# A change to a kernel

A Trainium2 kernel in raw Bass. Each change is traced through the code before it is run; then its result is given, and at the end why.

## The inputs

From the reference program:

~~~python
kernel_name = 'mk_cond_resid_d2_seqx_r2_c5e634'
_drawn_inputs = setup_inputs
def setup_inputs(seed: int=0):
    np.random.seed(seed)
    _w = jnp.asarray
    def _rec_inputs():
        import jax
        import jax.numpy as jnp
        _rk = jax.random.key(seed)
        x = -7.109e-05 + 0.9999 * jax.random.normal(jax.random.fold_in(_rk, 1), (128, 128, 1024), jnp.float32)
        _lenS = 128 - jax.random.randint(jax.random.fold_in(_rk, 7), (128,), 0, max(1, 128 // 4) + 1, jnp.int32)
        _lenS2 = 128 - jax.random.randint(jax.random.fold_in(_rk, 8), (128,), 0, max(1, 128 // 4) + 1, jnp.int32)
        itok_B_1_198 = jax.random.randint(jax.random.fold_in(_rk, 11), (128,), 1, 199, jnp.int32)
        itok_B_0_7 = jax.random.randint(jax.random.fold_in(_rk, 12), (128,), 0, 8, jnp.int32)
        fside_8xS_0 = -0.00162727 + 0.0609077 * jax.random.normal(jax.random.fold_in(_rk, 13), (8, 128), jnp.float32)
        return (x, itok_B_1_198, itok_B_0_7, fside_8xS_0)
    x, itok_B_1_198, itok_B_0_7, fside_8xS_0 = _rec_inputs()
    def _L0_cond_setup():
        import jax, jax.numpy as jnp
        import numpy as np
        B, C, T = (128, 128, 1024)
        S, D = (200, 128)
        key = jax.random.key(seed)
        k1, k2, k3 = jax.random.split(key, 3)
        x = jax.random.normal(k1, (B, C, T), dtype=jnp.float32)
        conditions = jax.random.randint(k2, (B,), 0, S, dtype=jnp.int64)
        weights = jax.random.normal(k3, (S, C, D), dtype=jnp.float32) / jnp.sqrt(jnp.float32(C))
        return {'x': x, 'conditions': conditions, 'weights': weights}
    _L0_cond_all = _L0_cond_setup()
    _L0_cond_in = {k: v for k, v in _L0_cond_all.items() if k in ('weights',)}
    del _L0_cond_all
    def _L1_cond_setup():
        import jax, jax.numpy as jnp
        import numpy as np
        B, C, T = (64, 128, 1024)
        D, N = (128, 8)
        key = jax.random.key(seed)
        k_x, k_s, k_w, k_b = jax.random.split(key, 4)
        scale = 1.0 / np.sqrt(C)
        x = jax.random.normal(k_x, (B, C, T), dtype=jnp.float32)
        subjects = jax.random.randint(k_s, (B,), 0, N, dtype=jnp.int64)
        weights = jax.random.normal(k_w, (N, C, D), dtype=jnp.float32) * scale
        bias = jax.random.normal(k_b, (N, D), dtype=jnp.float32) * scale
        return {'x': x, 'subjects': subjects, 'weights': weights, 'bias': bias}
    _L1_cond_all = _L1_cond_setup()
    _L1_cond_in = {k: v for k, v in _L1_cond_all.items() if k in ('weights',)}
    del _L1_cond_all
    return {'x': x, 'itok_B_1_198': itok_B_1_198, 'itok_B_0_7': itok_B_0_7, 'fside_8xS_0': fside_8xS_0, 'L0_cond_weights': _L0_cond_in['weights'], 'L1_cond_weights': _L1_cond_in['weights']}
def setup_inputs(seed=0):
    import zlib
    import numpy as np
    out = dict(_drawn_inputs(seed))
    spreads = {}
    factors = {}
    for name, (base, spread) in spreads.items():
        noise = np.random.default_rng([zlib.crc32(name.encode()), seed]).standard_normal(out[name].shape)
        drawn = base * np.exp(spread * noise) if base else spread * noise
        out[name] = jnp.asarray(drawn.astype(out[name].dtype))
    for name, factor in factors.items():
        out[name] = (out[name] * factor).astype(out[name].dtype)
    return out
~~~

## The kernel

This version passes the check below.

~~~python
from contextlib import ExitStack
import concourse.bass as bass
from concourse import mybir
F32 = mybir.dt.float32
I32 = mybir.dt.int32
ALU = mybir.AluOpType
ACT = mybir.ActivationFunctionType
def conditioned_residual_kernel(nc, x, cond, w0_t, w1_bias, out):
    NQ, C, QB, T = x.shape
    B = NQ * QB
    N0, _, D = w0_t.shape
    N1 = w1_bias.shape[1]
    assert C == D == 128
    PAIR = 2
    RING = 8
    QUAD = QB // PAIR
    QUADS = RING // QUAD
    PAIRS = B // PAIR
    ROUNDS = PAIRS // RING
    LAST = RING - 1
    ROUND_B = RING * PAIR
    HALF = T // 2
    MB = 2
    YB = 2
    AHEAD = QUADS - 1
    BY_PAIR = 2
    assert PAIRS % RING == 0 and HALF <= 512 and RING % MB == 0 and ROUND_B % YB == 0
    with ExitStack() as ctx:
        def sb(name, shape, dt=F32):
            return ctx.enter_context(nc.sbuf_tensor(name, shape, dt))
        def sem(name):
            return ctx.enter_context(nc.semaphore(name))
        xy = sb("xy", [C, RING, PAIR, T])
        w0_home = sb("w0_home", [C, B, D])
        w0_pick = sb("w0_pick", [C, RING, PAIR, D])
        j_all = sb("j_all", [C, N1, D + 1])
        j_pick = sb("j_pick", [C, RING, PAIR, D + 1])
        m_sb = sb("m_sb", [C, RING, PAIR, D])
        eye = sb("eye", [C, D])
        load_words = sb("load_words", [1, B, 2], I32)
        cond_words = sb("cond_words", [1, 2, B], I32)
        pick_words = sb("pick_words", [1, B, 2], I32)
        cond0_row = sb("cond0_row", [1, B])
        cond0_col = sb("cond0_col", [B, 1])
        ones = sb("ones", [1, B])
        batch_less_b = sb("batch_less_b", [B, B])
        same = sb("same", [B, B])
        same_batch = sb("same_batch", [B, B])
        home_less_b = sb("home_less_b", [B, 1])
        y_ps = ctx.enter_context(nc.psum_tensor("y_ps", [D, YB, 2, HALF], F32))
        m_ps = ctx.enter_context(nc.psum_tensor("m_ps", [C, MB, 512], F32))
        home_ps = ctx.enter_context(nc.psum_tensor("home_ps", [1, 512], F32))
        cond0_ps = ctx.enter_context(nc.psum_tensor("cond0_ps", [B, 512], F32))
        cond_loaded = sem("cond_loaded")
        ones_ready = sem("ones_ready")
        cond0_row_ready = sem("cond0_row_ready")
        cond0_spread = sem("cond0_spread")
        batch_counted = sem("batch_counted")
        home_step = sem("home_step")
        home_turned = sem("home_turned")
        home_ready = sem("home_ready")
        w1_loaded = sem("w1_loaded")
        pair_loaded = [sem(f"pair_loaded{s}") for s in range(QUAD)]
        x_loaded = [sem(f"x_loaded{q}") for q in range(QUADS)]
        w0_loaded = [sem(f"w0_loaded{s}") for s in range(RING)]
        stored = [sem(f"stored{q}") for q in range(QUADS)]
        last_x_loaded = [sem(f"last_x_loaded{n}") for n in range(2 * PAIR)]
        last_stored = sem("last_stored")
        eye_cleared = sem("eye_cleared")
        eye_ready = sem("eye_ready")
        j_ready = sem("j_ready")
        picked = sem("picked")
        product_ready = sem("product_ready")
        m_ready = [sem(f"m_ready{s}") for s in range(MB)]
        y_ready = sem("y_ready")
        left_out = [sem(f"left_out{s}") for s in range(YB)]
        right_out = [sem(f"right_out{s}") for s in range(YB)]
        def half(h):
            return slice(h * HALF, (h + 1) * HALF)
        def slots(q):
            return xy[:, q * QUAD:(q + 1) * QUAD, :, :].rearrange("c s k t -> c (s k t)")
        def quad_of(t, r, q):
            return t[bass.ds(r * QUADS + q, 1), :, :, :].rearrange("n c k t -> (n c) (k t)")
        def pair_of(t, n, s):
            return t[n, :, (s % QUAD) * PAIR:(s % QUAD + 1) * PAIR, :].rearrange("c k t -> c (k t)")
        def stored_once(r, q):
            return r * 16 + (16 if q < BY_PAIR else 0)
        block = ctx.enter_context(nc.Block())
        @block.sync
        def _(sp):
            def words_of(words):
                return nc.values_load_multi_w_load_instructions(
                    words, engines=(mybir.EngineType.SP,),
                    skip_runtime_bounds_check_because="each word is checked against its own range below")[1]
            def load_one(b, s, i, needed):
                sp.dma_start(w0_home[:, bass.ds(b, 1), :].rearrange("k b c -> k (b c)"),
                             w0_t[bass.ds(nc.s_assert_within(i, 0, N0 - 1), 1), :, :].rearrange("n k c -> (n k) c"),
                             cond=needed).then_inc(w0_loaded[s], 16)
            def load_w0_first(s):
                words = words_of(cond_words[0:1, 0, s * PAIR:(s + 1) * PAIR])
                for k in range(PAIR):
                    load_one(s * PAIR + k, s, words[k], None)
            def load_w0(r, s):
                sp.wait_ge(w0_loaded[s], r * (PAIR * 16))
                b = r * ROUND_B + s * PAIR
                words = words_of(load_words[0:1, bass.ds(b, PAIR), :].rearrange("o b f -> o (b f)"))
                for k in range(PAIR):
                    load_one(b + k, s, words[2 * k], nc.s_assert_within(words[2 * k + 1], 0, 1))
            def load_quad(r, q):
                sp.dma_start(slots(q), quad_of(x, r, q)).then_inc(x_loaded[q], 16)
            def load_pair(n, s, loaded):
                sp.dma_start(xy[:, s, :, :].rearrange("c k t -> c (k t)"), pair_of(x, n, s)).then_inc(loaded, 16)
            def wait_out(r, s):
                for k in range(PAIR):
                    b = s * PAIR + k
                    sp.wait_ge(left_out[b % YB], r * (ROUND_B // YB) + (b // YB + 1))
                    sp.wait_ge(right_out[b % YB], r * (ROUND_B // YB) + (b // YB + 1))
            def store_quad(r, q):
                wait_out(r, q * QUAD + QUAD - 1)
                sp.dma_start(quad_of(out, r, q), slots(q)).then_inc(stored[q], 16)
            def store_pair(r, s):
                wait_out(r, s)
                sp.dma_start(pair_of(out, r * QUADS + s // QUAD, s), xy[:, s, :, :].rearrange("c k t -> c (k t)"))\
                  .then_inc(stored[s // QUAD], 16)
            def load_quad_again(r, q):
                sp.wait_ge(stored[q], stored_once(r, q))
                load_quad(r, q)
            def load_w0_of(r, q):
                for s in range(q * QUAD, (q + 1) * QUAD):
                    load_w0(r, s)
            sp.dma_start(j_all[:].rearrange("c n d -> c (n d)"), w1_bias.rearrange("c n d -> c (n d)"))\
              .then_inc(w1_loaded, 16)
            for s in range(QUAD):
                load_pair(0, s, pair_loaded[s])
            sp.wait_ge(cond_loaded, 16)
            for q in range(QUADS):
                for s in range(q * QUAD, (q + 1) * QUAD):
                    load_w0_first(s)
                if q < QUADS - 1:
                    load_quad(0, q + 1)
            sp.wait_ge(home_ready, 4)
            load_w0_of(1, 0)
            for s in range(QUAD + 1):
                store_pair(0, s)
            load_quad_again(1, 0)
            load_w0_of(1, 1)
            store_pair(0, QUAD + 1)
            with sp.Fori(1, ROUNDS - 1) as r:
                for q in range(1, QUADS + 1):
                    now = (r, q) if q < QUADS else (r + 1, 0)
                    after = (r, q + 1) if q + 1 < QUADS else (r + 1, q + 1 - QUADS)
                    load_w0_of(*after)
                    store_quad(*((r, q - AHEAD) if q >= AHEAD else (r - 1, q - AHEAD + QUADS)))
                    load_quad_again(*now)
            for q in range(1, QUADS):
                if q < QUADS - 1:
                    load_w0_of(ROUNDS - 1, q + 1)
                store_quad(*((ROUNDS - 1, q - AHEAD) if q >= AHEAD else (ROUNDS - 2, q - AHEAD + QUADS)))
                if q < QUADS - 1:
                    load_quad_again(ROUNDS - 1, q)
            sp.wait_ge(stored[QUADS - 1], stored_once(ROUNDS - 1, QUADS - 1))
            load_pair(NQ - 1, LAST - 1, x_loaded[QUADS - 1])
            for k in range(PAIR):
                for h in range(2):
                    sp.dma_start(xy[:, LAST, k, half(h)], x[NQ - 1, :, QB - PAIR + k, half(h)])\
                      .then_inc(last_x_loaded[2 * k + h], 16)
            for q in range(1, QUADS - 1):
                store_quad(ROUNDS - 1, q)
            store_pair(ROUNDS - 1, LAST - 1)
            for k in range(PAIR):
                b = LAST * PAIR + k
                sp.wait_ge(left_out[b % YB], (ROUNDS - 1) * (ROUND_B // YB) + b // YB + 1)
                sp.dma_start(out[NQ - 1, :, QB - PAIR + k, half(0)], xy[:, LAST, k, half(0)]).then_inc(last_stored, 16)
            sp.wait_ge(last_stored, 2 * PAIR * 16)
        @block.gpsimd
        def _(pool):
            def pick(r, s):
                pool.wait_ge(w0_loaded[s], r * (PAIR * 16) + PAIR * 16)
                _, words = nc.values_load_multi_w_load_instructions(
                    pick_words[0:1, bass.ds(r * ROUND_B + s * PAIR, PAIR), :].rearrange("o b f -> o (b f)"),
                    engines=(mybir.EngineType.Pool,),
                    skip_runtime_bounds_check_because="each word is checked against its own range below")
                for k in range(PAIR):
                    home = nc.s_assert_within(words[2 * k], 0, B - 1)
                    i = nc.s_assert_within(words[2 * k + 1], 0, N1 - 1)
                    nc.gpsimd.tensor_copy(w0_pick[:, s, k, :],
                                          w0_home[:, bass.ds(home, 1), :].rearrange("k b c -> k (b c)"))
                    last = nc.gpsimd.tensor_copy(
                        j_pick[:, s, k, :], j_all[:, bass.ds(i, 1), :].rearrange("c n d -> c (n d)"))
                last.then_inc(picked, 1)
            def pick_first(s):
                _, words = nc.values_load_multi_w_load_instructions(
                    cond_words[0:1, 1, s * PAIR:(s + 1) * PAIR], engines=(mybir.EngineType.Pool,),
                    skip_runtime_bounds_check_because="each word is checked against its own range below")
                for k in range(PAIR):
                    i = nc.s_assert_within(words[k], 0, N1 - 1)
                    last = nc.gpsimd.tensor_copy(
                        j_pick[:, s, k, :], j_all[:, bass.ds(i, 1), :].rearrange("c n d -> c (n d)"))
                last.then_inc(picked, 1)
            nc.gpsimd.memset(ones[:], 1.0).then_inc(ones_ready, 1)
            nc.gpsimd.memset(eye[:], 0.0).then_inc(eye_cleared, 1)
            pool.wait_ge(eye_cleared, 1)
            nc.gpsimd.affine_select(out=eye[:], in_=eye[:], compare_op=ALU.not_equal, fill=1.0, base=0,
                                    pattern=[[-1, D]], channel_multiplier=1).then_inc(eye_ready, 1)
            nc.gpsimd.iota(batch_less_b[:], pattern=[[1, B]], base=-B, channel_multiplier=0,
                           allow_small_or_imprecise_dtypes=True).then_inc(batch_counted, 1)
            pool.wait_ge(cond_loaded, 16)
            pool.wait_ge(j_ready, 1)
            for s in range(RING):
                pick_first(s)
            pool.wait_ge(home_ready, 4)
            with pool.Fori(1, ROUNDS) as r:
                for s in range(RING):
                    pool.wait_ge(stored[s // QUAD], stored_once(r, s // QUAD))
                    pick(r, s)
        @block.tensor
        def _(pe):
            def product(r, s, first=False):
                pe.wait_ge(picked, r * RING + (s + 1))
                if first:
                    pe.wait_ge(w0_loaded[s], PAIR * 16)
                if not first or s >= MB:
                    pe.wait_ge(m_ready[s % MB], r * (RING // MB) + s // MB)
                for k in range(PAIR):
                    w0_of_k = w0_home[:, s * PAIR + k, :] if first else w0_pick[:, s, k, :]
                    last = nc.tensor.matmul(m_ps[:, s % MB, k * D:(k + 1) * D], w0_of_k,
                                            j_pick[:, s, k, 0:D], start=True, stop=True)
                last.then_inc(product_ready, 1)
            def results(r, s, k, first=False, last=False):
                b = s * PAIR + k
                if k == 0:
                    if first and s < QUAD:
                        pe.wait_ge(pair_loaded[s], 16)
                    elif not last:
                        pe.wait_ge(x_loaded[s // QUAD], r * 16 + (16 if s >= QUAD else 0))
                    pe.wait_ge(m_ready[s % MB], r * (RING // MB) + (s // MB + 1))
                for h in range(2):
                    if last:
                        pe.wait_ge(last_x_loaded[2 * k + h], 16)
                    if not first or b >= YB:
                        pe.wait_ge((left_out, right_out)[h][b % YB], r * (ROUND_B // YB) + b // YB)
                    nc.tensor.matmul(y_ps[:, b % YB, h, :], m_sb[:, s, k, :], xy[:, s, k, half(h)],
                                     start=True, stop=True).then_inc(y_ready, 1)
            pe.wait_ge(ones_ready, 1)
            pe.wait_ge(cond0_row_ready, 1)
            nc.tensor.matmul(cond0_ps[:, 0:B], ones[:], cond0_row[:], start=True, stop=True)
            nc.tensor.matmul(cond0_ps[:, B:B + 1], cond0_row[:], ones[0:1, 0:1], start=True, stop=True)\
              .then_inc(cond0_spread, 1)
            product(0, 0, first=True)
            pe.wait_ge(eye_ready, 1)
            pe.wait_ge(home_step, 4)
            nc.tensor.matmul(home_ps[0:1, 0:B], home_less_b[:], eye[:], start=True, stop=True)\
              .then_inc(home_turned, 1)
            for s in range(1, RING):
                results(0, s - 1, 0, first=True)
                product(0, s, first=True)
                results(0, s - 1, 1, first=True)
            with pe.Fori(1, ROUNDS) as r:
                results(r - 1, LAST, 0)
                product(r, 0)
                results(r - 1, LAST, 1)
                for s in range(1, RING):
                    results(r, s - 1, 0)
                    product(r, s)
                    results(r, s - 1, 1)
            for k in range(PAIR):
                results(ROUNDS - 1, LAST, k, last=True)
        @block.vector
        def _(dve):
            dve.wait_ge(cond_loaded, 16)
            nc.vector.tensor_copy(cond0_row[:], cond_words[:, 0, :]).then_inc(cond0_row_ready, 1)
            dve.wait_ge(w1_loaded, 16)
            dve.wait_ge(eye_ready, 1)
            nc.vector.tensor_tensor(j_all[:, :, 0:D], j_all[:, :, 0:D],
                                    eye[:].rearrange("c (o d) -> c o d", o=1).to_broadcast([C, N1, D]), ALU.add)\
              .then_inc(j_ready, 1)
            dve.wait_ge(cond0_spread, 1)
            nc.vector.tensor_copy(cond0_col[:], cond0_ps[:, B:B + 1]).then_inc(home_step, 1)
            dve.wait_ge(home_step, 1)
            nc.vector.tensor_scalar(same[:], cond0_ps[:, 0:B], cond0_col[:], None, ALU.is_equal).then_inc(home_step, 1)
            dve.wait_ge(home_step, 2)
            dve.wait_ge(batch_counted, 1)
            nc.vector.tensor_tensor(same_batch[:], same[:], batch_less_b[:], ALU.mult).then_inc(home_step, 1)
            dve.wait_ge(home_step, 3)
            nc.vector.tensor_reduce(home_less_b[:], same_batch[:], mybir.AxisListType.X, ALU.min)\
              .then_inc(home_step, 1)
            nc.vector.tensor_copy(load_words[:, :, 0], cond_words[:, 0, :]).then_inc(home_ready, 1)
            nc.vector.tensor_copy(pick_words[:, :, 1], cond_words[:, 1, :]).then_inc(home_ready, 1)
            dve.wait_ge(home_turned, 1)
            nc.vector.tensor_tensor(load_words[:, :, 1], home_ps[0:1, 0:B], batch_less_b[0:1, :], ALU.is_equal)\
              .then_inc(home_ready, 1)
            nc.vector.tensor_scalar(pick_words[:, :, 0], home_ps[0:1, 0:B], float(B), None, ALU.add)\
              .then_inc(home_ready, 1)
            def sum_m(r, s):
                dve.wait_ge(picked, r * RING + (s + 1))
                dve.wait_ge(product_ready, r * RING + (s + 1))
                nc.vector.tensor_tensor(m_sb[:, s, :, :],
                                        m_ps[:, s % MB, 0:PAIR * D].rearrange("c (k d) -> c k d", k=PAIR),
                                        j_pick[:, s, :, 0:D], ALU.add).then_inc(m_ready[s % MB], 1)
            def left(r, s, k):
                b = s * PAIR + k
                dve.wait_ge(y_ready, r * (2 * ROUND_B) + (2 * b + 1))
                nc.vector.tensor_scalar(xy[:, s, k, half(0)], y_ps[:, b % YB, 0, :], j_pick[:, s, k, D:D + 1], None,
                                        ALU.add).then_inc(left_out[b % YB], 1)
            sum_m(0, 0)
            with dve.Fori(0, ROUNDS - 1) as r:
                for s in range(RING):
                    left(r, s, 0)
                    sum_m(*((r, s + 1) if s < LAST else (r + 1, 0)))
                    left(r, s, 1)
            for s in range(RING):
                left(ROUNDS - 1, s, 0)
                if s < LAST:
                    sum_m(ROUNDS - 1, s + 1)
                left(ROUNDS - 1, s, 1)
        @block.scalar
        def _(act):
            def right(r, s, k):
                b = s * PAIR + k
                if k == 0:
                    act.wait_ge(picked, r * RING + (s + 1))
                act.wait_ge(y_ready, r * (2 * ROUND_B) + (2 * b + 2))
                nc.scalar.activation(xy[:, s, k, half(1)], y_ps[:, b % YB, 1, :], ACT.Identity,
                                     bias=j_pick[:, s, k, D:D + 1]).then_inc(right_out[b % YB], 1)
            act.dma_start(cond_words[:].rearrange("o f b -> o (f b)"), cond).then_inc(cond_loaded, 16)
            with act.Fori(0, ROUNDS - 1) as r:
                for s in range(RING):
                    for k in range(PAIR):
                        right(r, s, k)
            for s in range(RING - 1):
                for k in range(PAIR):
                    right(ROUNDS - 1, s, k)
            for k in range(PAIR):
                b = LAST * PAIR + k
                right(ROUNDS - 1, LAST, k)
                act.wait_ge(right_out[b % YB], (ROUNDS - 1) * (ROUND_B // YB) + b // YB + 1)
                act.dma_start(out[NQ - 1, :, QB - PAIR + k, half(1)], xy[:, LAST, k, half(1)]).then_inc(last_stored, 16)
            for q in range(QUADS):
                act.wait_ge(stored[q], stored_once(ROUNDS, q))
def kernel(x, itok_B_1_198, itok_B_0_7, fside_8xS_0, L0_cond_weights, L1_cond_weights):
    import numpy as np
    import concourse.bacc as bacc
    from concourse.bass_utils import run_bass_kernel_spmd
    nc = bacc.Bacc("TRN2", target_bir_lowering=False, num_devices=1)
    x = np.asarray(x)
    B, C, T = x.shape
    QB = 4
    x_quads = np.ascontiguousarray(x.reshape(B // QB, QB, C, T).transpose(0, 2, 1, 3))
    arrays = {
        "x": x_quads,
        "cond": np.concatenate([np.asarray(itok_B_1_198), np.asarray(itok_B_0_7)]).reshape(1, -1),
        "w0_t": np.ascontiguousarray(np.asarray(L0_cond_weights).transpose(0, 2, 1)),
        "w1_bias": np.concatenate([np.asarray(L1_cond_weights).transpose(1, 0, 2),
                                   np.asarray(fside_8xS_0).T[:, :, None]], axis=2),
    }
    aps = [nc.dram_tensor(name, a.shape, mybir.dt.from_np(a.dtype), kind="ExternalInput").ap()
           for name, a in arrays.items()]
    out = nc.dram_tensor("out", x_quads.shape, mybir.dt.from_np(x.dtype), kind="ExternalOutput").ap()
    conditioned_residual_kernel(nc, *aps, out)
    result = run_bass_kernel_spmd(nc, [arrays], core_ids=[0])
    return np.ascontiguousarray(result.results[0]["out"].transpose(0, 2, 1, 3)).reshape(B, C, T)
~~~

## The check

Each version is built for the chip and then run in the instruction-level simulator with its race detector on. The run must end, and the outputs must be finite and agree with the reference within bounds. A version can fail by a data race, a semaphore race, a deadlock, NaN or inf, wrong values, a read of memory that it has not written, or a refusal by the build. The simulator fills memory that was never written with NaN and refuses most reads of bytes that still belong to an earlier tile.

## Change 1, to the kernel above

~~~diff
--- before.py
+++ after.py
@@ -23,7 +23,6 @@
     MB = 2
     YB = 2
     AHEAD = QUADS - 1
-    BY_PAIR = 2
     assert PAIRS % RING == 0 and HALF <= 512 and RING % MB == 0 and ROUND_B % YB == 0
     with ExitStack() as ctx:
         def sb(name, shape, dt=F32):
@@ -84,7 +83,7 @@
         def pair_of(t, n, s):
             return t[n, :, (s % QUAD) * PAIR:(s % QUAD + 1) * PAIR, :].rearrange("c k t -> c (k t)")
         def stored_once(r, q):
-            return r * 16 + (16 if q < BY_PAIR else 0)
+            return r * (QUAD * 16)
         block = ctx.enter_context(nc.Block())
         @block.sync
         def _(sp):
@@ -116,8 +115,11 @@
                     sp.wait_ge(left_out[b % YB], r * (ROUND_B // YB) + (b // YB + 1))
                     sp.wait_ge(right_out[b % YB], r * (ROUND_B // YB) + (b // YB + 1))
             def store_quad(r, q):
-                wait_out(r, q * QUAD + QUAD - 1)
-                sp.dma_start(quad_of(out, r, q), slots(q)).then_inc(stored[q], 16)
+                for s in range(q * QUAD, (q + 1) * QUAD):
+                    wait_out(r, s)
+                    sp.dma_start(out[bass.ds(r * QUADS + q, 1), :, (s % QUAD) * PAIR:(s % QUAD + 1) * PAIR, :]
+                                 .rearrange("n c k t -> (n c) (k t)"),
+                                 xy[:, s, :, :].rearrange("c k t -> c (k t)")).then_inc(stored[q], 16)
             def store_pair(r, s):
                 wait_out(r, s)
                 sp.dma_start(pair_of(out, r * QUADS + s // QUAD, s), xy[:, s, :, :].rearrange("c k t -> c (k t)"))\
~~~

### Trace

1. The diff, hunk by hunk.
 - `BY_PAIR = 2` is removed; its only reader is the old `stored_once`.
 - `stored_once(r, q)` becomes `r * (QUAD * 16)`; it feeds waits on `stored[q]` in SP, Pool and Activation.
 - `store_quad` becomes QUAD stores, one per slot, each after `wait_out(r, s)`, each adding 16 to `stored[q]`; it touches `xy` slots and `out`.

2. Constants. x is (32, 128, 4, 1024), so NQ=32, QB=4, B=128. QUAD=2, RING=8, QUADS=4, PAIRS=64, ROUNDS=8, LAST=7, ROUND_B=16, AHEAD=3. `stored_once(r, q)` is now 32r for each q; before it was 16r+16 for q<2, else 16r.

3. Who increments `stored[q]`? `store_pair(0, s)` runs for s=0,1,2, then for s=3. Thus `stored[0]` gets 32 and `stored[1]` gets 32 from round 0. Every later store of q=0 or 1 goes through `store_quad`, now 32 a round. Quads 2 and 3 get 32 a round from round 0.

4. What does each wait ask for? `load_quad_again(1, 0)` waits `stored[0]` ≥ 32: both round-0 pairs are done. In the loop at r=1, q=1: `store_quad(0, 2)` (q<AHEAD, so (r-1, 1-3+4=2)), then `load_quad_again(1, 1)` waits `stored[1]` ≥ 32, met by the two pair stores. At q=2: `store_quad(0, 3)`, then `load_quad_again(1, 2)` waits `stored[2]` ≥ 32, both stores from q=1. At q=3: `store_quad(1, 0)`, then `load_quad_again(1, 3)`. At q=4: `store_quad(1, 1)`, then `load_quad_again(2, 0)` waits `stored[0]` ≥ 64: 32 plus 32. Consistent.

5. The loop bound and a middle trip. `sp.Fori(1, ROUNDS - 1)` runs r=1..6. At r=4, q=1, `store_quad(3, 2)` raises `stored[2]` to 128, and `load_quad_again(4, 2)` at q=2 asks for 128. At r=6, q=4: `store_quad(6, 1)`, then `load_quad_again(7, 0)` asks 224 of `stored[0]`, with rounds 0..6 giving 7*32=224.

6. The tail. q=1: `store_quad(6, 2)`, reload (7,1) asks 224. q=2: `store_quad(6, 3)`, reload (7,2) asks 224. q=3: `store_quad(7, 0)`. Then `stored[3]` ≥ `stored_once(7, 3)`=224, rounds 0..6 yielding 224. Then quads 1 and 2 are stored for round 7, and `store_pair(7, 6)` adds only 16 to `stored[3]`; slot 7 goes to `last_stored`.

7. Activation's final loop: `act.wait_ge(stored[q], stored_once(ROUNDS, q))` now asks 256 for every q. `stored[0]`: 32+7*32=256. `stored[1]`: 256. `stored[2]`: 256. `stored[3]`: rounds 0..6 give 224, and round 7 adds only `store_pair(ROUNDS - 1, LAST - 1)`, 16: total 240. Is there another incrementer? The slot-7 stores say `.then_inc(last_stored, 16)`, on both queues. So 256 is never reached. Checking the old count: `stored[3]` was 7*16+16=128 and asked 8*16=128, which fitted because a pair store and a quad store both added 16.

8. Does Pool stall as well? Before `pick(r, s)` Pool waits for 32r on `stored[s // QUAD]` with r up to 7: 224 at most, and all are met. SP's `last_stored` wait for 64 gets two left and two right stores, all issued before Activation's last waits. Only Activation hangs, at q=3.

9. Could shared semaphores trip a semaphore race first? Two DMAs in flight on `stored[q]`: the Trainium skill's DMA page warns that an intermediate count may mix completions of in-flight DMAs. Waits ask for 32r only, the whole sum of what has been issued until the reload; the next store of that quad follows a wait for it on SP. Pool's wait at 32r could see later increments only after SP passed the same value; SP's next round store needs `left_out`, which follows from `picked`, which follows Pool's wait. That order holds.

10. Data hazards: each slot store waits for its own left and right outputs, and the reload waits for both stores. The `out` slice `(s % QUAD) * PAIR` matches `pair_of`. With r a loop register, `bass.ds(r * QUADS + q, 1)` keeps the old form; s is a Python int. `wait_out` thresholds are unchanged in form. The wait for the first slot is an extra earlier one.

11. Finding: Activation's last wait asks 256 of `stored[3]`, where the kernel can supply 240. It is certain on any schedule, and no race is found ahead of it. The forecast is a deadlock at the end of the run.

Verdict before the run: it deadlocks (chance of passing: 3 in 100).

### Result

The version deadlocked.

~~~text
DeadlockException: Deadlock detected!
simulate(): machine quiescent with 5 timeline(s) still parked — deadlock:
  The program has branches, so an instruction said to be still to come may never run.
  Core 0: ACT is stuck at I-3193 (UnconditionalBranch, just after kernel.py:339): stored3 (Sem126) is 240 and must be >= 256. Everything found on this core that adds to it has run; SP I-1659 (DMACopy, kernel.py:125) is the last in program order.
  Core 0: DVE is stuck at I-3199 (EventSemaphore, just after kernel.py:305): barrier_Pool_Activation_PE_DVE_SP_release (Sem97) is 0 and must be >= 1. PL I-3204 (EventSemaphore) would add 4, but comes 1 instruction after I-3203, where PL is stuck.
  Core 0: PL is stuck at I-3203 (EventSemaphore): barrier_Pool_Activation_PE_DVE_SP_gather (Sem96) is 3 and must be >= 4. ACT I-3194 (Drain) would add 1, but comes 1 instruction after I-3193, where ACT is stuck.
  Core 0: SP is stuck at I-3201 (EventSemaphore, just after kernel.py:175): barrier_Pool_Activation_PE_DVE_SP_release (Sem97) is 0 and must be >= 1. PL I-3204 (EventSemaphore) would add 4, but comes 1 instruction after I-3203, where PL is stuck.
  Core 0: PE is stuck at I-3197 (EventSemaphore, just after kernel.py:244): barrier_Pool_Activation_PE_DVE_SP_release (Sem97) is 0 and must be >= 1. PL I-3204 (EventSemaphore) would add 4, but comes 1 instruction after I-3203, where PL is stuck.
~~~

## Trying a fix

Step 7 found this fault: ACT is stuck because `stored3` is 240 and must be >= 256, slot 7's last stores adding to `last_stored` instead. The final wait on `stored[QUADS - 1]` must ask 16 less; `stored_once` itself serves the other waits correctly and stays.

~~~diff
--- before.py
+++ after.py
@@ -339,5 +339,5 @@
                 act.dma_start(out[NQ - 1, :, QB - PAIR + k, half(1)], xy[:, LAST, k, half(1)]).then_inc(last_stored, 16)
             for q in range(QUADS):
-                act.wait_ge(stored[q], stored_once(ROUNDS, q))
+                act.wait_ge(stored[q], stored_once(ROUNDS, q) - (16 if q == QUADS - 1 else 0))
 def kernel(x, itok_B_1_198, itok_B_0_7, fside_8xS_0, L0_cond_weights, L1_cond_weights):
     import numpy as np
~~~

Activation now asks 256 of quads 0 to 2 and 240 of quad 3, exactly every increment issued, and SP still waits for 64 on `last_stored`. The remaining risk is a semaphore race: slot 6's store can add to `stored[3]` before Pool's wait for slot 7. That increment comes after SP's wait for the same counted stores, so it is ordered. A pass is likely. Chance of passing: 93 in 100.

The patched version passed the check.

The run confirms that 240 on `stored[3]` is the full count and that the simulator's race detector finds nothing in the split stores; the patched version was not run on a chip. The patch cures the fault: the closing wait still covers every store on `stored[3]`, and slot 7 stays covered by SP's wait on `last_stored`.

The forecast's sentence that slot 6's store "can add to `stored[3]` before Pool's wait for slot 7" is false. That store waits for both batches of slot 6. PE issues `results(r, s - 1, 1)`, the second batch, after `product(r, s)`, which for s=7 waits for slot 7's `picked` and so follows Pool's wait for slot 7. The forecast's other ground, SP's own wait for the counted stores, also holds. The split stores are kept, and neither order nor overlap is given up.

## Why change 1 failed

The rule is arithmetic in the code: a wait for at least a count can end only if the increments issued can reach that count. Before the change, a pair store and a quad store each added 16, so quad 3's peeled last round, one pair store, still added a full round's share: 7*16 + 16 met 8*16. A chip would hang too: the Trainium skill's page "Debugging Trainium Hangs" lists an unsatisfiable semaphore wait as a cause (not run there).

The trace in hindsight. Step 7 decided it. Its old count, 128 against 128, recounts correctly, as do the 32, 64, 128 and 224 of steps 4 to 6.

Step 8, "Only Activation hangs", is false: five timelines are parked. Activation is the root; Pool, DVE, SP and PE stop in the barrier behind it. Step 3's "Quads 2 and 3 get 32 a round from round 0" is also false for quad 3 in round 7, which gets 16; steps 6 and 7 count it correctly.

Step 8's "all issued before Activation's last waits" holds by program order only for the two right stores. The two left stores are on SP, and nothing orders them before Activation reaches those waits; SP needs nothing from those waits, so its count of 64 is still met.

The patched version keeps the split stores and the shared `stored[q]`, so its run bears out, for the simulator, the conclusions of steps 9 and 10.

To carry over. When one DMA is split into several that increment the same semaphore, recount every wait on it, the closing ones included, against the rounds that take a special path, such as a peeled last pair whose increments go to another semaphore.
